# A change to a kernel

A Trainium2 kernel in raw Bass. Each change is traced through the code before it is run; then its result is given, and at the end why.

## The inputs

From the reference program:

~~~python
kernel_name = 'mk_decoder_preln_d1_seqx_r8_393b5d'
~~~

The reference program's inputs, by name, type and shape:

~~~text
x: float32 [16, 128, 256]
ctx_512: float32 [16, 128, 64]
L0_attn_Wq: float32 [256, 2048]
L0_attn_Wk: float32 [256, 512]
L0_attn_Wv: float32 [256, 512]
L0_attn_Wo: float32 [2048, 256]
L0_attn_lam: float32 [16]
L0_xattn_Wq: float32 [2048, 256]
L0_xattn_w_kc_q: float32 [16, 128, 192]
L0_xattn_w_kc_kv: float32 [16, 128, 64]
L0_xattn_W_qr: float32 [16, 192, 64]
L0_xattn_W_kr: float32 [16, 64, 64]
L0_xattn_Wo: float32 [256, 2048]
L0_ffn_gate_w: float32 [16, 256]
L0_ffn_w1: float32 [16, 352, 256]
L0_ffn_w2: float32 [16, 256, 176]
L0_ffn_shared_w1: float32 [704, 256]
L0_ffn_shared_w2: float32 [256, 352]
~~~

## The kernel

This version passes the check below. Parts that the changes do not touch are left out, as marked.

~~~python
import concourse.bass as bass
from concourse import mybir
from contextlib import ExitStack
B, S, DM = 16, 128, 256
KT = DM // 128
CB = 4
NC = B // CB
CW = CB * S
H, HG = 16, 4
NG = H // HG
UN = B
WINDOW = 64
# ... lines 13 to 15 left out
XQ, XC = 192, 64
XT = HG * XQ // 128
XP = HG // 2
E, EI, SI, TOPK = 16, 176, 352, 6
IT = (E * EI + 384) // 128
TG = 5
CG = IT // TG
KC = 64
RB_WQ, RB_KCQ = 0, HG * DM
RB_QR = RB_KCQ + HG * XQ
RB_KR = RB_QR + XP * 2 * 2 * XQ
# ... lines 27 to 33 stand in the diff
    if isinstance(value, int) and value <= 0:
        return
    eng.wait_ge(sem, value)
def decoder_kernel(nc, x, ctx_in, in_wqk, in_wv, in_wo, in_lam, in_taba, in_rawb, in_tabb, in_kvtab,
                   in_rawc, in_gate, ident, mask, out):
    f32, f32r, bf16 = mybir.dt.float32, mybir.dt.float32r, mybir.dt.bfloat16
    ALU, ACT, AX = mybir.AluOpType, mybir.ActivationFunctionType, mybir.AxisListType
    ctx = ExitStack()
    def sem(name):
        return ctx.enter_context(nc.semaphore(name))
    def sb(stack, name, shape, dt=f32):
        return stack.enter_context(nc.sbuf_tensor(name, shape, dt))
    with ctx:
        x_sb = sb(ctx, "x_sb", [128, B, DM])
        xnf = sb(ctx, "xnf", [128, KT, B * S])
# ... lines 49 to 54 left out
        rstd = sb(ctx, "rstd", [128, B])
        mhalf = sb(ctx, "mhalf", [128, B])
        idf = sb(ctx, "idf", [128, 128])
# ... lines 58 to 64 stand in the diff
        ratio = sb(ctx, "ratio", [128, 2, 4])
        rho = sb(ctx, "rho", [128, 2, 4])
        rsum = sb(ctx, "rsum", [128, 2, 4])
# ... lines 68 to 94 left out
        kvtab = sb(bm, "kvtab", [128, 2, XC])
# ... lines 96 to 98 left out
        qr = sb(bm, "qr", [128, 2, XP, CW])
        kvr = sb(bm, "kvr", [128, B, 2, XC])
        eb = sb(bm, "eb", [128, 2, HG, S])
        ob = sb(bm, "ob", [128, 2, XP, S])
# ... lines 103 to 120 stand in the diff
        g8 = sb(cm, "g8", [128, B, 8])
        ggt = sb(cm, "ggt", [128, B, E])
        geq = sb(cm, "geq", [128, B, E])
        gcum = sb(cm, "gcum", [128, B, E])
        gone = sb(cm, "gone", [128, B, E])
        gr1 = sb(cm, "gr1", [128, B, E])
        gr2 = sb(cm, "gr2", [128, B, E])
        gmx = sb(cm, "gmx", [128, B])
        gsum = sb(cm, "gsum", [128, B])
# ... lines 130 to 135 stand in the diff
            return ps[:, n, :]
        def quads(ap):
            return ap.rearrange("p (h k) -> p h k", k=S)
        s_x = [sem(f"x_loaded{c}") for c in range(NC)]
        s_const, s_mask, s_cst = sem("identity_loaded"), sem("mask_loaded"), sem("const_ready")
        ln_st, ln_ag, ln_var = sem("ln_stats"), sem("ln_aggr"), sem("ln_var")
        ln_rs, ln_xt = sem("ln_rstd"), sem("ln_token_major")
        ln_tp, ln_f = sem("ln_transposed"), sem("ln_feature_major")
        ln_h, ln_l, ln_l2 = sem("ln_high"), sem("ln_low_first_tile"), sem("ln_low_second_tile")
        a_raw, a_tab = sem("a_raw_loaded"), sem("a_tables_loaded")
        a_wvl, a_wld = sem("a_wv_loaded"), sem("a_weights_loaded")
# ... lines 147 to 153 left out
        a_o, a_wo, a_y, a_nl = sem("a_o_ready"), sem("a_out"), sem("a_x_added"), sem("a_nlam_ready")
        b_raw_s, b_ctx = sem("b_raw_loaded"), sem("b_ctx_loaded")
        b_kv, b_kz = sem("b_kv_step"), sem("b_kv_zeroed")
        b_kvp, b_kvc = sem("b_kv_transposed"), sem("b_kv_block")
        b_it, b_if, b_m = sem("b_item_done"), sem("b_item_taken"), sem("b_high_and_m_ready")
        b_qr, b_qs = sem("b_qr"), sem("b_qr_ready")
        b_sc, b_mx, b_ex = sem("b_scores"), sem("b_negmax"), sem("b_exp")
        b_rs, b_dn = sem("b_rsum"), sem("b_weights_normed")
        b_tp, b_pt, b_pv = sem("b_transposed"), sem("b_pt_ready"), sem("b_pv")
        b_o, b_wo, b_y = sem("b_o_ready"), sem("b_out"), sem("b_x_added")
        c_raw_s = sem("c_raw_loaded")
# ... lines 165 to 171 stand in the diff
        s_out, s_cst2, c_gws = sem("out_stored"), sem("mhalf_ready"), sem("c_gate_weights_loaded")
        block = ctx.enter_context(nc.Block())
        A_ITEMS = ["k", "k'", "q0", "q1", "q2", "q3", "v"]
        AN, AV = len(A_ITEMS), A_ITEMS.index("v")
        A_SLOT = {(0, 0): 0, (0, 1): 1, (1, 0): 2, (1, 1): 3, (2, 0): 4, (2, 1): 5, (3, 0): 6}
        AW = AN - 1
        A_EXTRA = {("first", 3, 1): [("ln", 3, 0)], ("first", 3, 2): [("ln", 3, 1)],
# ... lines 179 to 184 left out
                   ("drain", 1, 0): [("ln", 6, 0)], ("drain", 1, 1): [("ln", 6, 1)], ("drain", 1, 2): [("qb", 0)],
                   ("drain", 2, 0): [("qb", 1)], ("drain", 2, 2): [("qb", 2), ("qb", 3)]}
        def a_part(first, final, drain):
            return "first" if first else "final" if final else "drain" if drain else ""
        A_START, A_TURNS = [[0, 1, 2, 3], [4, 5, 6]], 4
        def bcast(tab):
# ... lines 191 to 214 stand in the diff
        A_S, B_S = [ps[:, 0:2, :], ps[:, 2:4, :]], [ps[:, 0, :], ps[:, 1, :]]
        PTB, OB, YB, PJ, QRB = 4, 5, 6, 7, 7
        C_G, C_U, C_C = [2, 3], [4, 5], [6, 7]
        def ln_bank(c, kt):
# ... lines 219 to 228 stand in the diff
                if c == 0:
                    sp.dma_start(idf[:, :], ident).then_inc(s_const, 16)
                sp.dma_start(x_sb[:, CB * c:CB * (c + 1), :],
                             x[CB * c:CB * (c + 1)].rearrange("b p d -> p b d")).then_inc(s_x[c], 16)
                if c == 0:
                    sp.dma_start(raw_a[:, :, :], in_wqk[0]).then_inc(a_raw, 16)
                if c == 1:
                    sp.dma_start(taba[:, :, :], in_taba).then_inc(a_tab, 16)
                    sp.dma_start(maskf[:, :], mask).then_inc(s_mask, 16)
            sp.dma_start(wv[:, :, :], in_wv).then_inc(a_wvl, 16)
            sp.dma_start(nlam[:, :], in_lam).then_inc(a_wld, 16)
            sp.dma_start(wo[:, :, :], in_wo).then_inc(a_wld, 16)
            sp.dma_start(raw_b[:, :], in_rawb[0]).then_inc(b_raw_s, 16)
            with sp.Fori(0, NG - 1) as g:
                sp.wait_ge(a_lo, g * AW + AW)
                sp.dma_start(raw_a[:, :, :], in_wqk[bass.ds(g + 1, 1)].rearrange("o p k n -> p (o k) n"))\
                  .then_inc(a_raw, 16)
            sp.wait_ge(a_pf, NG * NC * AN)
            sp.wait_ge(a_k, NG * NC)
# ... lines 248 to 260 stand in the diff
                  .then_inc(c_raw_s, 16)
            for c in range(NC):
                sp.wait_ge(c_y, (CG - 1) * NC + c + 1)
                sp.dma_start(out[CB * c:CB * (c + 1)].rearrange("b p d -> p b d"),
                             x_sb[:, CB * c:CB * (c + 1), :]).then_inc(s_out, 16)
            sp.wait_ge(c_raw_s, 16 * (CG + 1))
            sp.wait_ge(s_out, 16 * NC)
        @block.tensor
        def _(pe):
            def three_pass(out_ap, wh, wl, c):
                tok = slice(CW * c, CW * (c + 1))
                steps = [(w(kt), m[:, kt, tok]) for kt in range(KT) for w, m in ((wh, xnh), (wh, xnl), (wl, xnh))]
# ... lines 273 to 275 left out
            def ln_turn(m, kt, bk):
                pe.wait_ge(ln_xt, m + 1)
                for j in range(CB):
                    last = pe.transpose(quads(bank(bk))[:, j, :], xnt[:, m % 2, j, 128 * kt:128 * (kt + 1)], idf[:, :])
                last.then_inc(ln_tp, 1)
            def ln_ready(m):
                pe.wait_ge(ln_l, m + 1)
                pe.wait_ge(ln_l2, m + 1)
            def layer_norm(stage):
                for c in range(NC):
                    for kt in range(KT):
                        if c >= 2:
                            pe.wait_ge(ln_h, 2 * (stage * NC + c - 2) + kt + 1)
                        ln_turn(stage * NC + c, kt, ln_bank(c, kt))
# ... lines 290 to 406 left out
            def b_do(g_to, c, what, n):
# ... lines 408 to 426 left out
                bk = bank(2 + n_par(n))
# ... lines 428 to 443 left out
            place = [0]
            def prep_of(g_to, t):
                if isinstance(g_to, int) and g_to == 0:
# ... lines 447 to 455 stand in the diff
                        if u:
                            pe.wait_ge(ln_h, 2 * (2 * NC - 1) + 1)
# ... lines 458 to 471 stand in the diff
                    if j == 0:
                        pe.wait_ge(b_qs, (g * NC + (c + 1)) * XP)
                    wait(pe, b_ex, n - 1)
# ... lines 475 to 479 left out
                if two:
                    pe.wait_ge(b_dn, n - 1)
# ... lines 482 to 494 left out
                if not (first and u < 3):
                    if u == 3:
                        pe.wait_ge(b_if, b_item(g, 2, 2, ("wco", 1)) + 1)
                    pe.wait_ge(b_o, n - 2)
                    wait(pe, b_y, n - 3)
                    for p in range(XP):
                        last = pe.matmul(ps[:, YB, 0:DM], ob[:, (u - 3) % 2, p, :], wco[:, p, :],
# ... lines 502 to 507 stand in the diff
                    ln_turn(c, kt, ln_bank(c, kt))
                if c == 0:
                    ln_ready(0)
# ... lines 511 to 527 left out
            item = XT + 4
            for what in B_FIRST[item:]:
                b_do(0, 0, what, item - 1 if what[0] == "qr" else item)
                item += what[0] != "qr"
# ... lines 532 to 560 stand in the diff
                    wait(pe, c_y, g * NC + c)
                par = (TG * c + t) % 2
                for j in range(CB):
# ... lines 564 to 569 left out
            def c_unit(g, c, t, first=False):
                k = TG * c + t
                v = g * (NC * TG) + k
# ... lines 573 to 578 stand in the diff
                wait(pe, c_hu, v - 1)
# ... lines 580 to 586 stand in the diff
                for t in range(TG):
                    c_unit(0, c, t, first=True)
# ... lines 589 to 594 left out
        def _(dve):
            def ln_stats(m):
                c = m % NC
                if m < NC:
                    dve.wait_ge(s_x[c], 16)
                else:
                    dve.wait_ge((a_y, b_y)[m // NC - 1], (NG - 1) * UN + CB * (c + 1))
                seqs = range(CB * c, CB * (c + 1))
                for b in seqs:
                    last = dve.bn_stats(stats[:, b, :], x_sb[:, b, :])
                last.then_inc(ln_st, 1)
                dve.wait_ge(ln_st, m + 1)
                for b in seqs:
                    last = dve.bn_aggr(mv[:, b, :], stats[:, b, :])
                last.then_inc(ln_ag, 1)
                dve.wait_ge(ln_ag, m + 1)
                dve.tensor_scalar(veps[:, CB * c:CB * (c + 1)], mv[:, CB * c:CB * (c + 1), 1], LN_EPS, None,
                                  ALU.add).then_inc(ln_var, 1)
            def ln_norm(m):
                c = m % NC
                dve.wait_ge(ln_rs, m + 1)
                wait(dve, ln_tp, 2 * (m - 2) + 2)
                for j in range(CB):
                    b = CB * c + j
                    last = dve.tensor_scalar(xnt[:, c % 2, j, :], x_sb[:, b, :], mv[:, b, 0:1], rstd[:, b:b + 1],
                                             ALU.subtract, ALU.mult)
                last.then_inc(ln_xt, 1)
            def ln_low(m):
                tok = slice(CW * (m % NC), CW * (m % NC + 1))
                dve.wait_ge(ln_h, 2 * m + 1)
                dve.tensor_tensor(xnl[:, 0, tok], xnf[:, 0, tok], xnh[:, 0, tok].bitcast(f32),
                                  ALU.subtract).then_inc(ln_l, 1)
            def layer_norm(stage):
                first = stage * NC
                for m in range(first, first + NC):
                    ln_stats(m)
                for m in range(first, first + NC):
                    ln_norm(m)
                    if m > first:
                        ln_low(m - 1)
                ln_low(first + NC - 1)
# ... lines 636 to 703 left out
                def slot(s, between):
                    if not drain and (j, s) in A_SLOT and not (final and c == NC - 1):
                        a_take(g + 1 if c == NC - 1 else g, (c + 1) % NC, A_SLOT[j, s], between)
                    else:
                        between()
                    for what in A_EXTRA.get((a_part(first, final, drain), u, s), []):
                        if what[0] == "prep":
                            b_take(what, what[1], None, what[1], bank(PJ))
                        if what[0] == "qb":
                            b_take(what, BF // 2 + what[1], (BF // 2 + what[1]) % 2, None)
# ... lines 714 to 747 left out
            def b_take(what, n, par, m_done, bk=None):
                kind, t = what
                if kind == "qr":
                    return
                if bk is None:
                    bk = bank(2 + par)
# ... lines 754 to 758 left out
                elif kind == "prep":
                    dve.wait_ge(b_m, m_done + 1)
                    last = dve.tensor_tensor(wbl[:, t, :, :].rearrange("p k n -> p (k n)"), bk[:, 0:256],
                                             wbh[:, t, :, :].rearrange("p k n -> p (k n)").bitcast(f32), ALU.subtract)
# ... lines 763 to 776 stand in the diff
                    wait(dve, b_ex, n - 1)
                    dve.tensor_reduce(negmax[:, u % 2, 0:HG], quads(B_S[u % 2]), axis=AX.X, op=ALU.max,
                                      negate=True).then_inc(b_mx, 1)
                if not (first and u < 1) and not (drain and u >= 1):
                    par = (u - 1) % 2
                    dve.wait_ge(b_ex, n)
                    wait(dve, b_dn, n - 2)
                    dve.reciprocal(rsum[:, par, :], sums[:, par, 0:HG]).then_inc(b_rs, 1)
                slot(1)
# ... lines 786 to 793 stand in the diff
            ln_low(0)
            dve.wait_ge(a_tab, 16)
# ... lines 796 to 798 left out
            dve.tensor_copy(idb[:, :], idf[:, :]).then_inc(s_cst, 1)
# ... lines 800 to 820 left out
            item = XT + 4
            for what in B_FIRST[item:]:
                b_take(what, item, item % 2, what[1])
                item += what[0] != "qr"
# ... lines 825 to 877 stand in the diff
                    dst = x_sb[:, CB * c + 2 * i:CB * c + 2 * i + 2, :].rearrange("p b d -> p (b d)")
                    last = dve.tensor_tensor(dst, bank(i), dst, ALU.add)
                last.then_inc(c_y, 1)
            def c_unit(g, c, t, first=False):
                k = TG * c + t
                v, par = g * (NC * TG) + k, k % 2
                dve.wait_ge(c_u, v + 1)
                dve.wait_ge(c_sg, v + 1)
# ... lines 886 to 897 stand in the diff
            with dve.Fori(1, CG) as g:
                for c in range(NC):
# ... lines 900 to 903 left out
        def _(act):
            def copy(dst, src):
                return act.activation(dst, src, ACT.Copy)
            def ln_take(m, kt, bk):
                tok = slice(CW * (m % NC), CW * (m % NC + 1))
                act.wait_ge(ln_tp, 2 * m + kt + 1)
                copy(xnf[:, kt, tok], bank(bk)).then_inc(ln_f, 1)
                copy(xnh[:, kt, tok], bank(bk)).then_inc(ln_h, 1)
            def layer_norm(stage):
                for c in range(NC):
                    for kt in range(KT):
                        ln_take(stage * NC + c, kt, ln_bank(c, kt))
# ... lines 916 to 983 left out
            def b_take(g_to, c, what, n, par, bk=None):
                kind, t = what
                if kind == "qr":
                    act.wait_ge(b_qr, (g_to * NC + c) * XP + (t + 1))
                    copy(qr[:, c % 2, t, :], bank(QRB)).then_inc(b_qs, 1)
                elif kind == "prep":
                    act.wait_ge(b_it, n + 1)
                    if bk is None:
# ... lines 992 to 1006 stand in the diff
                if two:
                    act.wait_ge(b_tp, n - 1)
                    wait(act, b_pv, n - 3)
                    copy(pt[:, u % 2, :, :], quads(bank(PTB))).then_inc(b_pt, 1)
                if not drain:
                    exps(n, u, 1, b_mx, b_ex, b_dn, lambda m, h: eb[:, u % 2, h, :])
                slot(1)
                if two:
# ... lines 1015 to 1022 stand in the diff
                for kt in range(KT):
                    ln_take(c, kt, ln_bank(c, kt))
# ... lines 1025 to 1037 left out
            act.wait_ge(a_wo, NG * UN)
            for what in B_STEP:
                b_take(0, 0, what, None, None)
# ... lines 1041 to 1074 stand in the diff
            for c in range(NC):
                for t in range(TG):
                    c_unit(0, c, t, first=True)
# ... lines 1078 to 1082 left out
        def _(pool):
            def ln_rstd(m):
                cs = slice(CB * (m % NC), CB * (m % NC + 1))
                pool.wait_ge(ln_var, m + 1)
                pool.tensor_tensor(rstd[:, cs], veps[:, cs], mhalf[:, cs], ALU.pow).then_inc(ln_rs, 1)
            def ln_low(m):
                tok = slice(CW * (m % NC), CW * (m % NC + 1))
                pool.wait_ge(ln_h, 2 * m + 2)
                pool.tensor_tensor(xnl[:, 1, tok], xnf[:, 1, tok], xnh[:, 1, tok].bitcast(f32),
                                   ALU.subtract).then_inc(ln_l2, 1)
            def layer_norm(stage):
                for m in range(stage * NC, (stage + 1) * NC):
                    ln_rstd(m)
                for m in range(stage * NC, (stage + 1) * NC):
                    ln_low(m)
# ... lines 1098 to 1107 left out
            def norm(n, par, ready, done, free, src, rec):
                pool.wait_ge(ready, n + 1)
                wait(pool, free, n - 1)
                pool.tensor_tensor(dnorm[:, par, :, :], src[:, par, :, :],
                                   rec[:, par, :].unsqueeze(2).broadcast_to([128, HG, S]), ALU.mult).then_inc(done, 1)
# ... lines 1113 to 1128 left out
                        if (j, s) in A_SLOT and A_SLOT[j, s] != AV:
                            a_low(g + 1, A_SLOT[j, s])
# ... lines 1131 to 1136 stand in the diff
                      ("drain", 0): [(ln_rstd, 6)]}
            pool.memset(mhalf[:, :], -0.5).then_inc(s_cst2, 1)
            pool.wait_ge(s_cst2, 1)
# ... lines 1140 to 1160 left out
            ln_low(2 * NC - 2)
            ln_rstd(2 * NC - 1)
            for u in range(1, UN):
# ... lines 1164 to 1181 stand in the diff
            for t in range(TG - 1):
                c_low(CG, t)
_OUT = ((B, S, DM), "float32")
def _tables(np):
# ... lines 1186 to 1196 left out
    a_tab = np.stack([cc(c, s) / 8, cc(s, c) / 8, cc(c, -c), cc(-s, s), cc(c, c), cc(s, s)], axis=1)
# ... lines 1198 to 1200 left out
    b_tab = np.stack([np.tile(cq, (2, 1)).reshape(3, 128, S), np.tile(sq, (2, 1)).reshape(3, 128, S)])
    b_tab = b_tab.transpose(2, 1, 0, 3)
# ... lines 1203 to 1207 left out
    sel = np.zeros((CG + 1, 128, TG, 128))
# ... lines 1209 to 1216 left out
def kernel(**inputs):
# ... lines 1218 to 1221 left out
    a_tab, b_tab, kvtab, mask, ident, sel = _tables(np)
# ... lines 1223 to 1225 left out
    def again(a):
        return np.concatenate([a, a[:1]], axis=0)
# ... lines 1228 to 1235 left out
    a_lam = np.broadcast_to(w["L0_attn_lam"][None, :], (128, H))
# ... lines 1237 to 1240 left out
    b_raw = np.zeros((NG, 128, RB_N), f)
# ... lines 1242 to 1262 left out
    dn = dn.reshape(CG, TG, 128, DM).transpose(0, 2, 1, 3)
    c_raw = again(np.concatenate([gu, dn], axis=3).reshape(CG, 128, TG * RC_T))
    c_raw = np.concatenate([c_raw, sel.reshape(CG + 1, 128, TG * 128)], axis=2)
# ... lines 1266 to 1272 stand in the diff
        a = np.ascontiguousarray(a)
        arrays[f"{name}_dram"] = a
        args[name] = nc.dram_tensor(f"{name}_dram", a.shape, mybir.dt.from_np(a.dtype), kind="ExternalInput").ap()
# ... lines 1276 to 1280 left out
~~~

## The check

Each version is built for the chip and then run in the instruction-level simulator with its race detector on. The run must end, and the outputs must be finite and agree with the reference within bounds. A version can fail by a data race, a semaphore race, a deadlock, NaN or inf, wrong values, a read of memory that it has not written, or a refusal by the build. The simulator fills memory that was never written with NaN and refuses most reads of bytes that still belong to an earlier tile.

## Change 1, to the kernel above

~~~diff
--- before.py
+++ after.py
@@ -27,7 +27,9 @@
 RB_KV = RB_KR + XP * 128
 RB_WO = RB_KV + HG * XC
 RB_N = RB_WO + HG * DM
-GATE_STEPS = 20
+GATE_STEPS = 21
+GP = 2
+GB = B // GP
 RC_T = 2 * KT * 128 + DM
 RC_N = TG * RC_T + TG * 128
 def wait(eng, sem, value):
@@ -58,7 +60,9 @@
         idb = sb(ctx, "idb", [128, 128], bf16)
         maskf = sb(ctx, "maskf", [128, 128])
         maskb = sb(ctx, "maskb", [128, 128], bf16)
-        raw_b = sb(ctx, "raw_b", [128, RB_N])
+        raw_w = sb(ctx, "raw_w", [128, max(RB_N, RC_N)])
+        raw_b, raw_c = raw_w[:, 0:RB_N], raw_w[:, 0:RC_N]
+        gw = sb(ctx, "gw", [128, KT, E])
         negmax = sb(ctx, "negmax", [128, 2, 8])
         sums = sb(ctx, "sums", [128, 2, 8])
         rec2 = sb(ctx, "rec2", [128, 2, 4])
@@ -103,18 +107,15 @@
         wco = sb(bm, "wco", [128, XP, DM])
         bm.close()
         cm = ExitStack()
-        raw_c = sb(cm, "raw_c", [128, RC_N])
         wch = sb(cm, "wch", [128, TG, RC_T], f32r)
         wcl = sb(cm, "wcl", [128, TG, RC_T], f32r)
-        sel = sb(cm, "sel", [KC, TG, 128], bf16)
-        gw = sb(cm, "gw", [128, KT, E])
-        combt = sb(cm, "combt", [KC, B * S], bf16)
-        cmb = sb(cm, "cmb", [128, B, KC], bf16)
         sg = sb(cm, "sg", [128, 2, CW])
         hu = sb(cm, "hu", [128, 2, CW])
         hh = sb(cm, "hh", [128, 2, CW])
         hhh = sb(cm, "hhh", [128, 2, CW], f32r)
-        hhl = sb(cm, "hhl", [128, 2, CW], f32r)
+        combt = sb(cm, "combt", [KC, B * S], bf16)
+        cmb = sb(cm, "cmb", [128, B, KC], bf16)
+        sel = sb(cm, "sel", [KC, TG, 128], bf16)
         gl = sb(cm, "gl", [128, B, E])
         ge = sb(cm, "ge", [128, B, E])
         gp = sb(cm, "gp", [128, B, E])
@@ -130,6 +131,7 @@
         grec = sb(cm, "grec", [128, B])
         gn = sb(cm, "gn", [128, B])
         glim = sb(cm, "glim", [128, B])
+        hhl = sb(cm, "hhl", [128, 2, CW], f32r)
         cm.close()
         ps = ctx.enter_context(nc.psum_tensor("ps", [128, 8, 512], f32))
         def bank(n):
@@ -165,7 +167,7 @@
         c_hi, c_lo = sem("c_w_high"), sem("c_w_low")
         c_lg, c_gs, c_ge = sem("c_logits"), sem("c_gate_step"), sem("c_gate_exp")
         c_ct, c_cc = sem("c_comb_transposed"), sem("c_comb_ready")
-        c_g, c_u, c_c = sem("c_gate_done"), sem("c_up_done"), sem("c_comb_spread")
+        c_z, c_g, c_u, c_c = sem("c_gate_constants"), sem("c_gate_done"), sem("c_up_done"), sem("c_comb_spread")
         c_sg, c_hu, c_h = sem("c_silu"), sem("c_silu_up"), sem("c_hidden_ready")
         c_hr, c_l = sem("c_hidden_high"), sem("c_hidden_low")
         c_dn, c_y = sem("c_down_done"), sem("c_x_added")
@@ -191,24 +193,32 @@
             return tab.unsqueeze(1).broadcast_to([128, CB, S])
         B_STEP = [("qb", 0), ("qb", 1), ("qb", 2), ("qb", 3), ("qr", 0), ("qb", 4), ("qb", 5), ("qr", 1)]
         B_PREP = {(10, 1): 0, (11, 0): 1, (11, 1): 2, (12, 0): 3, (12, 1): 4, (13, 0): 5}
-        def b_slot(u, s):
+        def b_slot(u, s, final=False):
+            if final and u >= UN - CB:
+                return []
+            if final and s < 2:
+                return [B_STEP[2 * (u % CB) + s]]
             if s == 2:
                 return [("wco", 0), ("wco", 1)] if u == 2 else []
             return [B_STEP[2 * (u % CB) + s]] + ([("prep", B_PREP[u, s])] if (u, s) in B_PREP else [])
-        B_PLACE = {}
-        for u_ in range(UN):
-            for s_ in range(3):
-                for what_ in b_slot(u_, s_):
-                    if what_[0] != "qr":
-                        B_PLACE[u_, s_, what_] = len(B_PLACE)
+        B_PLACES = {False: {}, True: {}}
+        for final_, places_ in B_PLACES.items():
+            for u_ in range(UN):
+                for s_ in range(3):
+                    for what_ in b_slot(u_, s_, final_):
+                        if what_[0] != "qr":
+                            places_[u_, s_, what_] = len(places_)
+        B_PLACE = B_PLACES[False]
         BN = len(B_PLACE)
+        def b_places(g):
+            return B_PLACES[isinstance(g, int) and g == NG - 1]
         B_FIRST = [("prep", t) for t in range(XT)] + B_STEP
         BF = 2 * XT
         assert BN % 2 == 0 and BF % 2 == 0
         def b_item(g, u, s, what):
-            return g * BN + (BF + B_PLACE[u, s, what])
+            return g * BN + (BF + b_places(g)[u, s, what])
         def b_last(g, u, s, kind, t):
-            ahead = [B_PLACE[k] for k in B_PLACE if k[2] == (kind, t) and (k[0], k[1]) <= (u, s)]
+            ahead = [n for k, n in b_places(g).items() if k[2] == (kind, t) and (k[0], k[1]) <= (u, s)]
             if ahead:
                 return g * BN + (BF + max(ahead))
             return (g - 1) * BN + (BF + max(B_PLACE[k] for k in B_PLACE if k[2] == (kind, t)))
@@ -219,10 +229,11 @@
             return 2 * (c % 2) + kt
         def a_over(eng):
             eng.wait_ge(a_y, NG * UN)
-        def b_over(eng):
-            eng.wait_ge(b_y, NG * UN)
-            eng.wait_ge(b_if, BF + NG * BN)
-            eng.wait_ge(b_qs, XP * (NG * NC + 1))
+        B_EXTRA = {("final", 12, 0): [("ln", 8, 0, 2), ("ln", 8, 1, 3)],
+                   ("final", 13, 0): [("ln", 9, 0, 7), ("ln", 9, 1, 2)],
+                   ("final", 14, 0): [("logits", 0, 3)],
+                   ("drain", 1, 0): [("ln", 10, 0, 2), ("ln", 10, 1, 3)],
+                   ("drain", 2, 2): [("comb", 0, 7), ("comb", 1, 0)]}
         @block.sync
         def _(sp):
             for c in range(NC):
@@ -248,13 +259,13 @@
             sp.dma_start(kvin[:, :, :], ctx_in.rearrange("b p d -> p b d")).then_inc(b_ctx, 16)
             sp.dma_start(kvtab[:, :, :], in_kvtab).then_inc(b_ctx, 16)
             sp.dma_start(tabb[:, :, :, :], in_tabb).then_inc(b_ctx, 16)
-            with sp.Fori(0, NG) as g:
+            sp.dma_start(gw[:, :, :], in_gate).then_inc(c_gws, 16)
+            with sp.Fori(0, NG - 1) as g:
                 sp.wait_ge(b_if, g * BN + (BF + B_PLACE[2, 2, ("wco", 1)] + 1))
                 sp.dma_start(raw_b[:, :], in_rawb[bass.ds(g + 1, 1)].rearrange("o p n -> p (o n)"))\
                   .then_inc(b_raw_s, 16)
-            b_over(sp)
+            sp.wait_ge(b_if, b_item(NG - 1, 2, 2, ("wco", 1)) + 1)
             sp.dma_start(raw_c[:, :], in_rawc[0]).then_inc(c_raw_s, 16)
-            sp.dma_start(gw[:, :, :], in_gate).then_inc(c_gws, 16)
             with sp.Fori(0, CG) as g:
                 sp.wait_ge(c_lo, g * TG + TG)
                 sp.dma_start(raw_c[:, :], in_rawc[bass.ds(g + 1, 1)].rearrange("o p n -> p (o n)"))\
@@ -447,9 +458,25 @@
                     return t
                 slots = [k for k in B_PLACE if k[2] == ("prep", t)]
                 return (g_to - 1) * BN + (BF + B_PLACE[slots[0]])
-            def b_unit(g, u, first=False, drain=False):
+            def b_unit(g, u, first=False, final=False, drain=False):
                 n, c, j = g * UN + u, u // CB, u % CB
                 def slot(s):
+                    for what in B_EXTRA.get((a_part(first, final, drain), u, s), []):
+                        if what[0] == "ln":
+                            if u == 13 and what[2] == 1:
+                                pe.wait_ge(ln_h, 2 * 8 + 1)
+                            if u == 12:
+                                pe.wait_ge(b_if, BF + (NG - 1) * BN + len(B_PLACES[True]))
+                            if u == 13 and what[2] == 0:
+                                pe.wait_ge(b_qs, XP * NG * NC)
+                            if drain:
+                                pe.wait_ge(ln_h, 2 * 9 + 2)
+                                pe.wait_ge(c_gs, 1)
+                            ln_turn(*what[1:])
+                        elif what[0] == "logits":
+                            c_logits(*what[1:])
+                        else:
+                            c_turn(*what[1:])
                     if drain:
                         return
                     if first and s == 1 and u < KT:
@@ -458,14 +485,14 @@
                         ln_turn(2 * NC - 1, u, QRB)
                     if first and c < NC - 1 and (u % CB, s) == (0, 0):
                         ln_ready(NC + c + 1)
-                    for what in b_slot(u, s):
+                    for what in b_slot(u, s, final):
                         ahead = c == NC - 1 or what[0] == "prep"
                         g_to = g + 1 if ahead and what[0] != "wco" else g
                         if what[0] == "qr":
                             item = b_last(g, u, s, "qb", 3 * what[1] + 2)
                         else:
                             item = b_item(g, u, s, what)
-                            place[0] = B_PLACE[u, s, what]
+                            place[0] = b_places(g)[u, s, what]
                         b_do(g_to, (c + 1) % NC, what, item)
                 slot(0)
                 if not drain:
@@ -502,6 +529,23 @@
                                          start=p == 0, stop=p == XP - 1)
                     last.then_inc(b_wo, 1)
                 slot(2)
+            def c_logits(p, bk):
+                pe.wait_ge(c_gws, 16)
+                pe.wait_ge(ln_f, (2 * NC + (p + 1) * NC // GP) * KT)
+                if p == 0:
+                    pe.wait_ge(ln_h, 2 * 8 + 2)
+                for i in range(GB):
+                    b = GB * p + i
+                    for kt in range(KT):
+                        last = pe.matmul(ps[:, bk, E * i:E * (i + 1)], xnf[:, kt, S * b:S * (b + 1)], gw[:, kt, :],
+                                         start=kt == 0, stop=kt == KT - 1)
+                last.then_inc(c_lg, 1)
+            def c_turn(r, bk):
+                pe.wait_ge(c_gs, (r // (NC // GP) + 1) * GATE_STEPS)
+                tb = ps[0:KC, bk, :].bitcast(bf16)
+                for j in range(CB):
+                    last = pe.transpose(tb[:, S * j:S * (j + 1)], cmb[:, CB * r + j, :], idb[:, :])
+                last.then_inc(c_ct, 1)
             pe.wait_ge(s_const, 16)
             for c in range(len(A_START)):
                 for kt in range(KT):
@@ -532,29 +576,15 @@
             pe.wait_ge(a_y, NG * UN)
             for u in range(UN):
                 b_unit(0, u, first=True)
-            with pe.Fori(1, NG) as g:
+            with pe.Fori(1, NG - 1) as g:
                 for u in range(UN):
                     b_unit(g, u)
+            for u in range(UN):
+                b_unit(NG - 1, u, final=True)
             for u in range(3):
                 b_unit(NG, u, drain=True)
-            layer_norm(2)
-            pe.wait_ge(c_gws, 16)
-            pe.wait_ge(ln_f, 3 * NC * KT)
-            for b in range(B):
-                for kt in range(KT):
-                    last = pe.matmul(ps[:, 4, E * b:E * (b + 1)], xnf[:, kt, S * b:S * (b + 1)], gw[:, kt, :],
-                                     start=kt == 0, stop=kt == KT - 1)
-            last.then_inc(c_lg, 1)
-            pe.wait_ge(c_gs, GATE_STEPS)
-            for r in range(NC):
-                tb = ps[0:KC, 5, :].bitcast(bf16)
-                if r >= 1:
-                    pe.wait_ge(c_cc, r)
-                for j in range(CB):
-                    last = pe.transpose(tb[:, S * j:S * (j + 1)], cmb[:, CB * r + j, :], idb[:, :])
-                last.then_inc(c_ct, 1)
-            pe.wait_ge(c_cc, NC)
-            ln_ready(3 * NC - 1)
+            pe.wait_ge(b_y, NG * UN)
+            pe.wait_ge(c_cc, NC // GP)
             def c_down(v, g, c, t):
                 pe.wait_ge(c_l, v + 1)
                 if t == 0:
@@ -573,6 +603,8 @@
                 if c == 0:
                     pe.wait_ge(c_lo, g * TG + (t + 1))
                 tok = slice(CW * c, CW * (c + 1))
+                if first and t == 0:
+                    ln_ready(2 * NC + c)
                 wait(pe, c_sg, v - 1)
                 three_pass(bank(C_G[k % 2]), lambda kt: wch[:, t, 128 * kt:128 * (kt + 1)],
                            lambda kt: wcl[:, t, 128 * kt:128 * (kt + 1)], c).then_inc(c_g, 1)
@@ -580,7 +612,18 @@
                 three_pass(bank(C_U[k % 2]), lambda kt: wch[:, t, 256 + 128 * kt:384 + 128 * kt],
                            lambda kt: wcl[:, t, 256 + 128 * kt:384 + 128 * kt], c).then_inc(c_u, 1)
                 wait(pe, c_h, v - 1)
+                if first and k == 2:
+                    c_logits(1, C_C[0])
+                    pe.wait_ge(c_gs, GATE_STEPS + 1)
+                if first and k in (6, 8):
+                    c_turn(k // 2 - 1, C_C[0])
+                    pe.wait_ge(c_cc, k // 2)
                 pe.matmul(bank(C_C[k % 2]), sel[:, t, :], combt[:, tok], start=True, stop=True).then_inc(c_c, 1)
+                if first and k == 0:
+                    for kt in range(KT):
+                        ln_turn(3 * NC - 1, kt, kt)
+                if first and k == 1:
+                    pe.wait_ge(ln_h, 3 * NC * KT)
                 if not (first and k == 0):
                     c_down(v - 1, g if k else g - 1, ((k - 1) // TG) % NC, (k - 1) % TG)
             for c in range(NC):
@@ -763,14 +806,14 @@
                 else:
                     last = dve.tensor_copy(wco[:, t, :], bk[:, 0:DM])
                 last.then_inc(b_if, 1)
-            def b_unit(g, u, first=False, drain=False):
+            def b_unit(g, u, first=False, final=False, drain=False):
                 n = g * UN + u
                 def slot(s):
                     if drain:
                         return
-                    for what in b_slot(u, s):
+                    for what in b_slot(u, s, final):
                         if what[0] != "qr":
-                            b_take(what, b_item(g, u, s, what), B_PLACE[u, s, what] % 2, (g + 1) * XT + what[1])
+                            b_take(what, b_item(g, u, s, what), b_places(g)[u, s, what] % 2, (g + 1) * XT + what[1])
                 slot(0)
                 if not drain:
                     dve.wait_ge(b_sc, n + 1)
@@ -786,8 +829,70 @@
                 if not (first and u < 3):
                     add_x((u - 3) % UN, b_wo, n - 3, b_y)
                 slot(2)
+                if final or drain:
+                    for f, *arg in B_SIDE.get((a_part(first, final, drain), u), []):
+                        f(*arg)
                 if first and u == 2:
                     ln_low(2 * NC - 1)
+            B_SIDE = {("final", 7): [(lambda: ln_stats(8),)], ("final", 8): [(lambda: ln_norm(8),)],
+                      ("final", 11): [(lambda: ln_stats(9),)], ("final", 12): [(lambda: ln_norm(9),), (lambda: ln_low(8),)],
+                      ("final", 13): [(lambda: ln_low(9),), (lambda: c_zero(0),)],
+                      ("final", 14): [(lambda: gate_take(0, 3),), (lambda: gate(0, 0),)],
+                      ("final", 15): [(lambda: gate(0, 1),), (lambda: gate(0, 2),), (lambda: ln_stats(10),)],
+                      ("drain", 0): [(lambda: ln_norm(10),), (lambda: gate(0, 3),)],
+                      ("drain", 1): [(lambda: gate(0, 4),)], ("drain", 2): [(lambda: ln_low(10),), (lambda: ln_stats(11),)]}
+            steps = [0]
+            def step(ins):
+                steps[0] += 1
+                ins.then_inc(c_gs, 1)
+                dve.wait_ge(c_gs, steps[0])
+            def c_zero(_):
+                dve.wait_ge(b_qr, XP * NG * NC)
+                dve.memset(cmb[:, :, :], 0.0).then_inc(c_z, 1)
+                dve.memset(gone[:, :, :], 1.0).then_inc(c_z, 1)
+                dve.wait_ge(c_z, 2)
+                dve.memset(cmb[:, :, 3 * E:3 * E + 1], 1.0)
+                dve.memset(gone[:, :, 0:1], 0.0)
+            def gate_take(p, bk):
+                dve.wait_ge(c_lg, p + 1)
+                step(dve.tensor_copy(gl[:, GB * p:GB * (p + 1), :],
+                                     ps[:, bk, 0:GB * E].rearrange("p (b e) -> p b e", e=E)))
+            def gate(p, i):
+                bs = slice(GB * p, GB * (p + 1))
+                flat = "p b e -> p (b e)"
+                def over_e(ap):
+                    return ap.unsqueeze(2).broadcast_to([128, GB, E])
+                thr = g8[:, bs, TOPK - 1:TOPK].broadcast_to([128, GB, E])
+                if i == 0:
+                    step(dve.tensor_reduce(gmx[:, bs], gl[:, bs, :], axis=AX.X, op=ALU.max, negate=True))
+                    step(dve.tensor_tensor(gl[:, bs, :], gl[:, bs, :], over_e(gmx[:, bs]), ALU.add))
+                elif i == 1:
+                    dve.wait_ge(c_ge, p + 1)
+                    step(dve.tensor_reduce(gsum[:, bs], ge[:, bs, :], axis=AX.X, op=ALU.add))
+                    step(dve.reciprocal(grec[:, bs], gsum[:, bs]))
+                    step(dve.tensor_tensor(gp[:, bs, :], ge[:, bs, :], over_e(grec[:, bs]), ALU.mult))
+                    for b in range(GB * p, GB * (p + 1)):
+                        last = dve.max(g8[:, b, :], gp[:, b, :])
+                    step(last)
+                elif i == 2:
+                    step(dve.tensor_tensor(ggt[:, bs, :], gp[:, bs, :], thr, ALU.is_gt))
+                    step(dve.tensor_tensor(geq[:, bs, :], gp[:, bs, :], thr, ALU.is_equal))
+                    step(dve.tensor_reduce(gn[:, bs], ggt[:, bs, :], axis=AX.X, op=ALU.add))
+                    step(dve.tensor_scalar(glim[:, bs], gn[:, bs], -1.0, float(TOPK), ALU.mult, ALU.add))
+                    step(dve.tensor_tensor_scan(gcum[:, bs, :].rearrange(flat), gone[:, bs, :].rearrange(flat),
+                                                geq[:, bs, :].rearrange(flat), 0.0, ALU.mult, ALU.add))
+                elif i == 3:
+                    step(dve.tensor_tensor(gcum[:, bs, :], gcum[:, bs, :], over_e(glim[:, bs]), ALU.is_le))
+                    step(dve.tensor_tensor(gcum[:, bs, :], gcum[:, bs, :], geq[:, bs, :], ALU.mult))
+                    step(dve.tensor_tensor(gcum[:, bs, :], gcum[:, bs, :], ggt[:, bs, :], ALU.add))
+                    step(dve.tensor_tensor(gp[:, bs, :], gp[:, bs, :], gcum[:, bs, :], ALU.mult))
+                else:
+                    step(dve.tensor_copy(cmb[:, bs, 0:E], gp[:, bs, :]))
+                    step(dve.tensor_tensor(gr1[:, bs, :], gp[:, bs, :], cmb[:, bs, 0:E], ALU.subtract))
+                    step(dve.tensor_copy(cmb[:, bs, E:2 * E], gr1[:, bs, :]))
+                    step(dve.tensor_tensor(gr2[:, bs, :], gr1[:, bs, :], cmb[:, bs, E:2 * E], ALU.subtract))
+                    step(dve.tensor_copy(cmb[:, bs, 2 * E:3 * E], gr2[:, bs, :]))
+                    assert steps[0] == (p + 1) * GATE_STEPS
             ln_stats(0)
             ln_norm(0)
             ln_stats(1)
@@ -825,53 +930,13 @@
             ln_norm(2 * NC - 1)
             for u in range(UN):
                 b_unit(0, u, first=True)
-            with dve.Fori(1, NG) as g:
+            with dve.Fori(1, NG - 1) as g:
                 for u in range(UN):
                     b_unit(g, u)
+            for u in range(UN):
+                b_unit(NG - 1, u, final=True)
             for u in range(3):
                 b_unit(NG, u, drain=True)
-            b_over(dve)
-            layer_norm(2)
-            steps = [0]
-            def step(ins):
-                steps[0] += 1
-                ins.then_inc(c_gs, 1)
-                dve.wait_ge(c_gs, steps[0])
-            def over_e(ap):
-                return ap.unsqueeze(2).broadcast_to([128, B, E])
-            logits = ps[:, 4, 0:B * E].rearrange("p (b e) -> p b e", e=E)
-            dve.memset(cmb[:, :, :], 0.0)
-            dve.memset(gone[:, :, :], 1.0)
-            dve.wait_ge(c_lg, 1)
-            step(dve.tensor_reduce(gmx[:, :], logits, axis=AX.X, op=ALU.max, negate=True))
-            step(dve.tensor_tensor(gl[:, :, :], logits, over_e(gmx[:, :]), ALU.add))
-            dve.memset(cmb[:, :, 3 * E:3 * E + 1], 1.0)
-            dve.memset(gone[:, :, 0:1], 0.0)
-            dve.wait_ge(c_ge, 1)
-            step(dve.tensor_reduce(gsum[:, :], ge[:, :, :], axis=AX.X, op=ALU.add))
-            step(dve.reciprocal(grec[:, :], gsum[:, :]))
-            step(dve.tensor_tensor(gp[:, :, :], ge[:, :, :], over_e(grec[:, :]), ALU.mult))
-            for b in range(B):
-                last = dve.max(g8[:, b, :], gp[:, b, :])
-            step(last)
-            thr = g8[:, :, TOPK - 1:TOPK].broadcast_to([128, B, E])
-            step(dve.tensor_tensor(ggt[:, :, :], gp[:, :, :], thr, ALU.is_gt))
-            step(dve.tensor_tensor(geq[:, :, :], gp[:, :, :], thr, ALU.is_equal))
-            step(dve.tensor_reduce(gn[:, :], ggt[:, :, :], axis=AX.X, op=ALU.add))
-            step(dve.tensor_scalar(glim[:, :], gn[:, :], -1.0, float(TOPK), ALU.mult, ALU.add))
-            flat = "p b e -> p (b e)"
-            step(dve.tensor_tensor_scan(gcum[:, :, :].rearrange(flat), gone[:, :, :].rearrange(flat),
-                                        geq[:, :, :].rearrange(flat), 0.0, ALU.mult, ALU.add))
-            step(dve.tensor_tensor(gcum[:, :, :], gcum[:, :, :], over_e(glim[:, :]), ALU.is_le))
-            step(dve.tensor_tensor(gcum[:, :, :], gcum[:, :, :], geq[:, :, :], ALU.mult))
-            step(dve.tensor_tensor(gcum[:, :, :], gcum[:, :, :], ggt[:, :, :], ALU.add))
-            step(dve.tensor_tensor(gp[:, :, :], gp[:, :, :], gcum[:, :, :], ALU.mult))
-            step(dve.tensor_copy(cmb[:, :, 0:E], gp[:, :, :]))
-            step(dve.tensor_tensor(gr1[:, :, :], gp[:, :, :], cmb[:, :, 0:E], ALU.subtract))
-            step(dve.tensor_copy(cmb[:, :, E:2 * E], gr1[:, :, :]))
-            step(dve.tensor_tensor(gr2[:, :, :], gr1[:, :, :], cmb[:, :, E:2 * E], ALU.subtract))
-            step(dve.tensor_copy(cmb[:, :, 2 * E:3 * E], gr2[:, :, :]))
-            assert steps[0] == GATE_STEPS
             def c_add(v, c, added):
                 dve.wait_ge(c_dn, v + 1)
                 for i in range(2):
@@ -886,12 +951,27 @@
                 dve.tensor_tensor(hu[:, par, :], bank(C_U[par]), sg[:, par, :], ALU.mult).then_inc(c_hu, 1)
                 dve.wait_ge(c_hu, v + 1)
                 dve.wait_ge(c_c, v + 1)
+                if first and k == 2:
+                    gate_take(1, C_C[0])
+                    dve.wait_ge(c_c, v + 1)
                 dve.tensor_tensor(hh[:, par, :], bank(C_C[par]), hu[:, par, :], ALU.mult).then_inc(c_h, 1)
                 dve.wait_ge(c_hr, v + 1)
                 dve.tensor_tensor(hhl[:, par, :], hh[:, par, :], hhh[:, par, :].bitcast(f32), ALU.subtract)\
                    .then_inc(c_l, 1)
                 if t == 0 and not (first and k == 0):
                     c_add(v - 1, (c - 1) % NC, None)
+                if first and k == 1:
+                    ln_low(3 * NC - 1)
+                if first and k == 2:
+                    gate(1, 0)
+                if first and k == 3:
+                    gate(1, 1)
+                if first and k == 4:
+                    gate(1, 2)
+                if first and k == 5:
+                    gate(1, 3)
+                    gate(1, 4)
+            ln_norm(3 * NC - 1)
             for c in range(NC):
                 for t in range(TG):
                     c_unit(0, c, t, first=True)
@@ -992,15 +1072,26 @@
                         bk = bank(2 + par)
                     copy(wbh[:, t, :, :].rearrange("p k n -> p (k n)"), bk[:, 0:256])
                     copy(mq[:, t, :, :].rearrange("p k n -> p (k n)"), bk[:, 256:512]).then_inc(b_m, 1)
-            def b_unit(g, u, first=False, drain=False):
+            def b_unit(g, u, first=False, final=False, drain=False):
                 n, c = g * UN + u, u // CB
                 def slot(s):
+                    for what in B_EXTRA.get((a_part(first, final, drain), u, s), []):
+                        if what[0] == "ln":
+                            ln_take(*what[1:])
+                        elif what[0] == "comb":
+                            c_take_comb(*what[1:])
+                    if final and s == 2 and u >= UN - CB:
+                        c_high(0, u - (UN - CB))
+                    if final and (u, s) == (UN - 1, 2):
+                        c_high(0, TG - 1)
+                    if final and (u, s) == (UN - 1, 1):
+                        gate_exp(0)
                     if drain:
                         return
-                    for what in b_slot(u, s):
+                    for what in b_slot(u, s, final):
                         if what[0] in ("qr", "prep"):
                             item = None if what[0] == "qr" else b_item(g, u, s, what)
-                            par = None if item is None else B_PLACE[u, s, what] % 2
+                            par = None if item is None else b_places(g)[u, s, what] % 2
                             b_take(g + 1 if c == NC - 1 else g, (c + 1) % NC, what, item, par)
                 slot(0)
                 two = not (first and u < 2) and not (drain and u >= 2)
@@ -1015,8 +1106,21 @@
                     act.wait_ge(b_pv, n - 1)
                     wait(act, b_wo, n - 3)
                     copy(ob[:, (u - 2) % 2, :, :].rearrange("p k n -> p (k n)"), ps[:, OB, 0:XP * S]).then_inc(b_o, 1)
+                slot(2)
                 if first and u < KT:
                     ln_take(2 * NC - 1, u, QRB)
+            def c_high(g_to, t):
+                act.wait_ge(c_raw_s, g_to * 16 + 16)
+                s0 = TG * RC_T + 128 * t
+                copy(sel[:, t, :], raw_c[0:KC, s0:s0 + 128])
+                copy(wch[:, t, :], raw_c[:, RC_T * t:RC_T * (t + 1)]).then_inc(c_hi, 1)
+            def gate_exp(p):
+                bs = slice(GB * p, GB * (p + 1))
+                act.wait_ge(c_gs, p * GATE_STEPS + 3)
+                act.activation(ge[:, bs, :], gl[:, bs, :], ACT.Exp).then_inc(c_ge, 1)
+            def c_take_comb(r, bk):
+                act.wait_ge(c_ct, r + 1)
+                copy(combt[:, CW * r:CW * (r + 1)], ps[0:KC, bk, :].bitcast(bf16)[:, 0:CW]).then_inc(c_cc, 1)
             for tile in range(2):
                 a_high(0, tile)
             for c in range(len(A_START)):
@@ -1041,34 +1145,29 @@
             act.wait_ge(a_dn, NG * UN)
             for u in range(UN):
                 b_unit(0, u, first=True)
-            with act.Fori(1, NG) as g:
+            with act.Fori(1, NG - 1) as g:
                 for u in range(UN):
                     b_unit(g, u)
+            for u in range(UN):
+                b_unit(NG - 1, u, final=True)
             for u in range(2):
                 b_unit(NG, u, drain=True)
-            def c_high(g_to, t):
-                act.wait_ge(c_raw_s, g_to * 16 + 16)
-                s0 = TG * RC_T + 128 * t
-                copy(sel[:, t, :], raw_c[0:KC, s0:s0 + 128])
-                copy(wch[:, t, :], raw_c[:, RC_T * t:RC_T * (t + 1)]).then_inc(c_hi, 1)
-            b_over(act)
-            layer_norm(2)
-            for t in range(TG):
-                c_high(0, t)
-            act.wait_ge(c_gs, 2)
-            act.activation(ge[:, :, :], gl[:, :, :], ACT.Exp).then_inc(c_ge, 1)
-            for r in range(NC):
-                act.wait_ge(c_ct, r + 1)
-                copy(combt[:, CW * r:CW * (r + 1)], ps[0:KC, 5, :].bitcast(bf16)[:, 0:CW]).then_inc(c_cc, 1)
             def c_unit(g, c, t, first=False):
                 k = TG * c + t
                 v, par = g * (NC * TG) + k, k % 2
                 act.wait_ge(c_g, v + 1)
                 wait(act, c_hu, v - 1)
                 act.activation(sg[:, par, :], bank(C_G[par]), ACT.Silu).then_inc(c_sg, 1)
+                if first and k in (6, 8):
+                    c_take_comb(k // 2 - 1, C_C[0])
                 act.wait_ge(c_h, v + 1)
                 wait(act, c_dn, v - 1)
                 copy(hhh[:, par, :], hh[:, par, :]).then_inc(c_hr, 1)
+                if first and k == 0:
+                    for kt in range(KT):
+                        ln_take(3 * NC - 1, kt, kt)
+                if first and k == 2:
+                    gate_exp(1)
                 if (c == NC - 1 and t >= 1) or (k == 0 and not first):
                     act.wait_ge(c_dn, v)
                     c_high(g if k == 0 else g + 1, (t - 1) % TG)
@@ -1131,6 +1230,10 @@
             def kbd_zero(_):
                 pool.wait_ge(a_sc, NG * UN - CB)
                 pool.memset(kbd[:, :, :, :], 0.0).then_inc(b_kz, 1)
+            def c_low(g_to, t):
+                pool.wait_ge(c_hi, g_to * TG + (t + 1))
+                pool.tensor_tensor(wcl[:, t, :], raw_c[:, RC_T * t:RC_T * (t + 1)], wch[:, t, :].bitcast(f32),
+                                   ALU.subtract).then_inc(c_lo, 1)
             A_SIDE = {("first", 4): [(ln_low, 3)],
                       ("final", 8): [(ln_rstd, 4)], ("final", 12): [(ln_low, 4), (kbd_zero, 0)],
                       ("final", 13): [(ln_rstd, 5)], ("final", 15): [(ln_low, 5)],
@@ -1164,18 +1267,27 @@
                 norm(u - 1, (u - 1) % 2, b_rs, b_dn, b_tp, eb, rsum)
                 if u == 2:
                     ln_low(2 * NC - 1)
-            with pool.Fori(1, NG) as g:
+            with pool.Fori(1, NG - 1) as g:
                 for u in range(UN):
                     norm(g * UN + (u - 1), (u - 1) % 2, b_rs, b_dn, b_tp, eb, rsum)
-            norm(NG * UN - 1, (UN - 1) % 2, b_rs, b_dn, b_tp, eb, rsum)
-            def c_low(g_to, t):
-                pool.wait_ge(c_hi, g_to * TG + (t + 1))
-                pool.tensor_tensor(wcl[:, t, :], raw_c[:, RC_T * t:RC_T * (t + 1)], wch[:, t, :].bitcast(f32),
-                                   ALU.subtract).then_inc(c_lo, 1)
-            b_over(pool)
-            layer_norm(2)
-            for t in range(TG):
+            for u in range(UN + 1):
+                n = (NG - 1) * UN + u - 1
+                norm(n, n % 2, b_rs, b_dn, b_tp, eb, rsum)
+                if u == 7:
+                    ln_rstd(2 * NC)
+                if u == 11:
+                    ln_rstd(2 * NC + 1)
+                if u in (12, 13):
+                    ln_low(2 * NC + u - 12)
+                if u in (14, 15):
+                    c_low(0, u - 14)
+                if u == 15:
+                    ln_rstd(2 * NC + 2)
+            for t in range(2, TG):
                 c_low(0, t)
+            ln_low(2 * NC + 2)
+            ln_rstd(3 * NC - 1)
+            ln_low(3 * NC - 1)
             with pool.Fori(1, CG) as g:
                 for t in range(TG):
                     c_low(g, t)
@@ -1266,7 +1378,7 @@
     c_gate = rows(w["L0_ffn_gate_w"].T)
     nc = _bacc.Bacc("TRN2", target_bir_lowering=False, num_devices=1)
     given = dict(x=w["x"], ctx_in=w["ctx_512"], in_wqk=np.stack(a_wqk), in_wv=a_wv, in_wo=a_wo,
-                 in_lam=a_lam, in_taba=a_tab, in_rawb=again(b_raw), in_tabb=b_tab, in_kvtab=kvtab, in_rawc=c_raw,
+                 in_lam=a_lam, in_taba=a_tab, in_rawb=b_raw, in_tabb=b_tab, in_kvtab=kvtab, in_rawc=c_raw,
                  in_gate=c_gate, ident=ident, mask=mask)
     arrays, args = {}, {}
     for name, a in given.items():
~~~

### Trace

1. The hunks in order.
- Constants: `GATE_STEPS` 20→21, new `GP`, `GB = 8`.
- `raw_w` unites `raw_b` and `raw_c` in `ctx`, and `gw` moves to `ctx`.
- `cm` is reordered: `combt`, `cmb`, `sel` move and `hhl` goes last. New semaphore `c_z`.
- `b_slot(..., final)`, `B_PLACES`, `b_places`, `b_item` and `b_last` get a shorter final schedule. `b_over` is removed and `B_EXTRA` added.
- SP: `gw` loads early, the `raw_b` loop is one trip shorter, and `raw_c` waits only on `b_if`.
- PE: extra turns in `slot`, `c_logits`, `c_turn`, a final group, and LN, logits and combine work inside the first `c_unit`s (banks 0, 1, 2, 3, 6, 7).
- DVE: `B_SIDE`, a split gate, `c_zero`, and first-unit hooks.
- ACT: extras in `slot`, plus `c_high`, `gate_exp`, `c_take_comb`, and first-unit hooks.
- Pool: `c_low` moves up and a final group is added. Host: `in_rawb=b_raw`.

2. Space. `RB_N` is 1024+768+1536+256+256+1024 = 4864 words; `RC_N` is 5·768+640 = 4480. The maximum is 4864, so `raw_w` is no larger than the old `raw_b`. `gw` adds 2·16·4 = 128 bytes to `ctx`, and `cm` loses `raw_c`. Space is no concern.

3. SP and `raw_w`. Does `in_rawc[0]` overwrite B weights still being read? The wait is `b_item(NG - 1, 2, 2, ("wco", 1)) + 1`, the same item that used to gate reloading `raw_b`. After u=2 the final `b_slot` issues only `qb` and `qr`, no `prep` or `wco`. The last group needs no reload, so `Fori(0, NG - 1)` loads indices 1 to 3 and `b_raw` without `again` has exactly 4. Closed, as far as the printed users of `raw_b` go.

4. Final places. Units 0 to 11 give 24 entries, 6 of them `qr`, so 18, plus two `wco`: 20 places. PE at u=12 waits `BF + (NG - 1) * BN + 20`, and DVE increments `b_if` once per final item in `b_take`, reaching that at u=11. Does the parity differ between engines? All three take `b_places(g)`, and `BN` = 24+6+2 = 32 is even. Closed.

5. LN chunks in the final group. `ln_stats(8)` at DVE u=7 needs `b_y` ≥ 48+4; `add_x((u - 3) % UN, ...)` has by then added seqs 0 to 4, so it is met. `ln_stats(9)` needs 8 and has 9; `ln_stats(10)` needs 12 and has 13; `ln_stats(11)` at drain 2 needs 16 and has 16. Pool runs `ln_rstd(8)` after `norm` of unit 6, then DVE u=8 runs `ln_norm(8)`. For the `xnt` slot, `ln_norm(10)` waits `ln_tp` ≥ 18, both transposes of chunk 8. `xnh` chunk 0 of stage B was last read in earlier PE program order; the Trainium skill states that matmuls complete in program order. Closed.

6. Banks. Chunk 8 uses banks 2 and 3 after every `b_if`. Chunk 9 uses bank 7 after `b_qs` ≥ `XP * NG * NC`, and bank 2 after `ln_h` ≥ 17. Logits go to bank 3 after `ln_h` ≥ 18. Chunk 10 returns to bank 2 after `ln_h` ≥ 20 and to bank 3 after `c_gs` ≥ 1, which is the `gate_take` read. No collision is found in these.

7. Gate count. `gate_take` 1; `gate` parts 2, 4, 5, 4, 5: total 21, equal to `GATE_STEPS`. `gate_exp(0)` waits `c_gs` ≥ 3, which is after the add into `gl`. DVE at u=14 reaches 3; ACT at u=15 slot 1 then gives `c_ge` = 1; DVE at u=15 `gate(0, 1)` proceeds. `gate(0, 4)` at drain 1 reaches 21, which PE's `c_turn(0, 7)` at drain 2 awaits. No cycle so far.

8. Combine turns 0 and 1. `B_EXTRA` holds `("drain", 2, 2): [("comb", 0, 7), ("comb", 1, 0)]`. Which engines visit key ("drain", 2, 2)?
- PE: `for u in range(3): b_unit(NG, u, drain=True)`, so u=2, `slot(2)` runs `c_turn(0, 7)` and `c_turn(1, 0)`; `c_ct` reaches 2.
- ACT: its loop after the final group is `for u in range(2): b_unit(NG, u, drain=True)`. Only u=0 and u=1 are visited, so the `elif what[0] == "comb": c_take_comb(*what[1:])` branch is never taken.

The two turns have no ACT reader there.

9. Could another place do it? `c_cc` is incremented by `c_take_comb`. Its other printed call is in the ACT `c_unit`: `if first and k in (6, 8): c_take_comb(k // 2 - 1, C_C[0])`, with r = 2 and 3. The old loop `for r in range(NC)` that took every turn is removed. The ACT code from the final group to `c_unit` is printed in full: the drain loop is followed directly by `def c_unit`. The unprinted tail after `c_unit(0, c, t, first=True)` comes later in ACT program order.

10. What PE does next. After the drain it runs `pe.wait_ge(b_y, NG * UN)`, met by DVE at drain 2, then `pe.wait_ge(c_cc, NC // GP)`, which needs 2. `c_cc` is 0. ACT goes on to `c_unit(0, 0, 0, first=True)`, whose first wait is `act.wait_ge(c_g, v + 1)` = 1. `c_g` is incremented by the gate matmuls of PE's `c_unit`, which lie behind the `c_cc` wait. ACT cannot reach k=6 either, and those calls themselves wait for `c_ct` ≥ 3. PE waits for ACT and ACT waits for PE.

11. The others follow. DVE passes `ln_norm(11)` once Pool's `ln_rstd(11)` is done, then stops at `c_unit`'s `c_u` ≥ 1. Pool stops at `ln_low(3 * NC - 1)`, needing `ln_h` ≥ 24, whose transposes sit in PE's `c_unit` at k=0. SP waits for `c_y`. Nothing outside the cycle can release it.

12. Earlier hazards. `c_high(0, 0)` at ACT u=12 writes `wch` over space that A or B buffers held, and Pool's `c_low` likewise writes `wcl`. The start of `bm` is left out, so the exact overlap cannot be formed. The move of `hhl` to the end and the b_qr wait in `c_zero` show the overlay being ordered, but they do not prove it. A race there is possible, not shown.

13. Forecast: the certain fault is the cycle of steps 8 to 10, a missing third ACT drain unit that leaves `c_cc` at 0 on every schedule. A race from the memory overlay could come before it but rests on unseen lines. The run should hang at `pe.wait_ge(c_cc, NC // GP)`.

Verdict before the run: it deadlocks (chance of passing: 3 in 100).

### Result

The version deadlocked.

~~~text
DeadlockException: Deadlock detected!
simulate(): machine quiescent with 14 timeline(s) still parked — deadlock:
  Core 0: PE waits for ACT, ACT waits for PE.
  The program has branches, so an instruction said to be still to come may never run.
  Core 0: PE is stuck at I-4279 (EventSemaphore, just before kernel.py:285): c_comb_ready (Sem173) is 0 and must be >= 2. ACT I-10553 (Activation, kernel.py:986) would add 1, but comes 29 instructions after I-10510, where ACT is stuck; 1 more instructi
~~~

## Trying a fix

Steps 8 to 10: `c_ready`-side semaphore `c_comb_ready` is 0, needs 2; ACT lacks drain unit 2. The message is cut. A second printed cycle follows at k=2: DVE waits `c_c` ≥ 3 before `gate_take`, while PE needs `c_gs` ≥ 22 before that increment. Both need mending.

~~~diff
--- before.py
+++ after.py
@@ -951,8 +951,7 @@
                 dve.tensor_tensor(hu[:, par, :], bank(C_U[par]), sg[:, par, :], ALU.mult).then_inc(c_hu, 1)
                 dve.wait_ge(c_hu, v + 1)
-                dve.wait_ge(c_c, v + 1)
                 if first and k == 2:
                     gate_take(1, C_C[0])
-                    dve.wait_ge(c_c, v + 1)
+                dve.wait_ge(c_c, v + 1)
                 dve.tensor_tensor(hh[:, par, :], bank(C_C[par]), hu[:, par, :], ALU.mult).then_inc(c_h, 1)
                 dve.wait_ge(c_hr, v + 1)
@@ -1151,5 +1150,5 @@
             for u in range(UN):
                 b_unit(NG - 1, u, final=True)
-            for u in range(2):
+            for u in range(3):
                 b_unit(NG, u, drain=True)
             def c_unit(g, c, t, first=False):
~~~

ACT's guard `drain and u >= 2` already turns off the attention work, so unit 2 only takes turns 0 and 1 and brings `c_cc` to 2. At k=2 `gate_take` raises `c_gs` to 22, PE then reuses bank 6, and DVE waits for `c_c`. The printed counts reach 42 and `c_cc` 4. The remaining risk is the overlay of B and C buffers, whose start is left out; it is moderate. Chance of passing: 77 in 100.

The patched version passed the check.

The run confirms that both edited cycles are gone together, and it shows no overlay race in the simulator; the patched version was not run on a chip. Neither hunk was run alone. In the cause, "`c_ready`-side semaphore" names nothing in the code: the semaphore is `c_cc`, made by `sem("c_comb_ready")`. The patch cures the fault: it adds the missing drain visit, puts one wait after `gate_take`, drops its duplicate, and gives up no part of the change.

## Why change 1 failed

A wait needs an increment that can be reached without passing the wait itself. The rule comes from the code and the message. Before the change, the `for r in range(NC)` loops on PE and ACT made and took every combine turn, and all the gate steps came before the first `c_unit`, so no gate step stood behind a `c_c` wait.

For the k=2 cycle the rule is the same across two semaphores: of two engines that hand work to each other, one has to signal before it waits. That cycle was read from the code; no run showed it alone.

A chip would hang too: the Trainium skill, in "Debugging Trainium Hangs", names unsatisfiable semaphore waits as a cause.

The trace in hindsight. The forecast was right. Step 8 decided it by comparing the two drain loops, and step 10 closed the cycle.

Step 11 is false in "SP waits for `c_y`": `CG` is 25 // 5 = 5, and in `Fori(0, CG)` trip 0 passes at `c_lo` ≥ 5, but trip 1 needs 10 with only five increments made, so SP parks on `c_lo`.

The trace also never examined k=2, where `c_c` ≥ 3 on DVE and `c_gs` ≥ 22 on PE form a second cycle, removed in the patched version. Step 12 rested on left-out lines; the patched version, which keeps that overlay, shows no race in the simulator.

To carry over. When per-engine schedules share one table keyed by unit and slot, check that every engine's loop visits each key it has work for. Where work that waits for a partner engine is inserted before an existing increment, check that the partner does not wait on that increment before it gives the signal that the work needs.
